# Moving an eleventh embedding feature from row gathers to one-hot table look-ups, with a short last transpose group

A Trainium2 kernel in raw Bass, reviewed for correctness before it was run.

## The reference

~~~python
import numpy as np
import jax
import jax.numpy as jnp
def _softmax(x, axis=-1):
    return jax.nn.softmax(x, axis=axis)
def _gelu(x):
    return jax.nn.gelu(x, approximate=True)
def _silu(x):
    return jax.nn.silu(x)
def _sigmoid(x):
    return jax.nn.sigmoid(x)
def _layernorm(x, axis=-1, eps=1e-05):
    m = jnp.mean(x, axis=axis, keepdims=True)
    v = jnp.var(x, axis=axis, keepdims=True)
    return (x - m) / jnp.sqrt(v + eps)
def _scatter_add(tgt, idx, src, axis=0):
    return tgt.at[idx].add(src)
def _segment_sum(src, seg, n):
    return jax.ops.segment_sum(src, seg, n)
kernel_name = 'mk_dlrm_tower_d1_rec_r8_8f63c8'
def setup_inputs(seed: int=0):
    np.random.seed(seed)
    _w = jnp.asarray
    def _rec_inputs():
        import jax
        import jax.numpy as jnp
        _tk = jax.random.key(seed)
        ids = jnp.stack([jax.random.randint(jax.random.fold_in(_tk, 200 + f), (2048,), 0, v, jnp.int32) for f, v in enumerate([1250, 1000, 1250, 12500, 1250, 1000, 125000, 1000, 1250, 1000, 12500, 1250, 1250, 1250, 1250, 1250, 1250, 1000, 1250, 1250, 1000, 1250, 1000, 12500, 1000, 1000])], axis=1)
        tbl_0 = 0.05 * jax.random.normal(jax.random.fold_in(_tk, 500 + 0), (1250, 128), jnp.float32)
        tbl_1 = 0.05 * jax.random.normal(jax.random.fold_in(_tk, 500 + 1), (1000, 128), jnp.float32)
        tbl_2 = 0.05 * jax.random.normal(jax.random.fold_in(_tk, 500 + 2), (1250, 128), jnp.float32)
        tbl_3 = 0.05 * jax.random.normal(jax.random.fold_in(_tk, 500 + 3), (12500, 128), jnp.float32)
        tbl_4 = 0.05 * jax.random.normal(jax.random.fold_in(_tk, 500 + 4), (1250, 128), jnp.float32)
        tbl_5 = 0.05 * jax.random.normal(jax.random.fold_in(_tk, 500 + 5), (1000, 128), jnp.float32)
        tbl_6 = 0.05 * jax.random.normal(jax.random.fold_in(_tk, 500 + 6), (125000, 128), jnp.float32)
        tbl_7 = 0.05 * jax.random.normal(jax.random.fold_in(_tk, 500 + 7), (1000, 128), jnp.float32)
        tbl_8 = 0.05 * jax.random.normal(jax.random.fold_in(_tk, 500 + 8), (1250, 128), jnp.float32)
        tbl_9 = 0.05 * jax.random.normal(jax.random.fold_in(_tk, 500 + 9), (1000, 128), jnp.float32)
        tbl_10 = 0.05 * jax.random.normal(jax.random.fold_in(_tk, 500 + 10), (12500, 128), jnp.float32)
        tbl_11 = 0.05 * jax.random.normal(jax.random.fold_in(_tk, 500 + 11), (1250, 128), jnp.float32)
        tbl_12 = 0.05 * jax.random.normal(jax.random.fold_in(_tk, 500 + 12), (1250, 128), jnp.float32)
        tbl_13 = 0.05 * jax.random.normal(jax.random.fold_in(_tk, 500 + 13), (1250, 128), jnp.float32)
        tbl_14 = 0.05 * jax.random.normal(jax.random.fold_in(_tk, 500 + 14), (1250, 128), jnp.float32)
        tbl_15 = 0.05 * jax.random.normal(jax.random.fold_in(_tk, 500 + 15), (1250, 128), jnp.float32)
        tbl_16 = 0.05 * jax.random.normal(jax.random.fold_in(_tk, 500 + 16), (1250, 128), jnp.float32)
        tbl_17 = 0.05 * jax.random.normal(jax.random.fold_in(_tk, 500 + 17), (1000, 128), jnp.float32)
        tbl_18 = 0.05 * jax.random.normal(jax.random.fold_in(_tk, 500 + 18), (1250, 128), jnp.float32)
        tbl_19 = 0.05 * jax.random.normal(jax.random.fold_in(_tk, 500 + 19), (1250, 128), jnp.float32)
        tbl_20 = 0.05 * jax.random.normal(jax.random.fold_in(_tk, 500 + 20), (1000, 128), jnp.float32)
        tbl_21 = 0.05 * jax.random.normal(jax.random.fold_in(_tk, 500 + 21), (1250, 128), jnp.float32)
        tbl_22 = 0.05 * jax.random.normal(jax.random.fold_in(_tk, 500 + 22), (1000, 128), jnp.float32)
        tbl_23 = 0.05 * jax.random.normal(jax.random.fold_in(_tk, 500 + 23), (12500, 128), jnp.float32)
        tbl_24 = 0.05 * jax.random.normal(jax.random.fold_in(_tk, 500 + 24), (1000, 128), jnp.float32)
        tbl_25 = 0.05 * jax.random.normal(jax.random.fold_in(_tk, 500 + 25), (1000, 128), jnp.float32)
        _rk = jax.random.fold_in(_tk, 7)
        r_dense_features = -0.000520686 + 1.00062 * jax.random.normal(jax.random.fold_in(_rk, 101), (2048, 128), jnp.float32)
        W_top1 = 0.0405887 * jax.random.normal(jax.random.fold_in(_tk, 801), (607, 512), jnp.float32)
        W_top2 = 0.0441942 * jax.random.normal(jax.random.fold_in(_tk, 802), (512, 256), jnp.float32)
        W_top3 = 0.0625 * jax.random.normal(jax.random.fold_in(_tk, 803), (256, 1), jnp.float32)
        b_top1 = jnp.zeros((512,), jnp.float32)
        b_top2 = jnp.zeros((256,), jnp.float32)
        return (r_dense_features, ids, tbl_0, tbl_1, tbl_2, tbl_3, tbl_4, tbl_5, tbl_6, tbl_7, tbl_8, tbl_9, tbl_10, tbl_11, tbl_12, tbl_13, tbl_14, tbl_15, tbl_16, tbl_17, tbl_18, tbl_19, tbl_20, tbl_21, tbl_22, tbl_23, tbl_24, tbl_25, W_top1, b_top1, W_top2, b_top2, W_top3)
    r_dense_features, ids, tbl_0, tbl_1, tbl_2, tbl_3, tbl_4, tbl_5, tbl_6, tbl_7, tbl_8, tbl_9, tbl_10, tbl_11, tbl_12, tbl_13, tbl_14, tbl_15, tbl_16, tbl_17, tbl_18, tbl_19, tbl_20, tbl_21, tbl_22, tbl_23, tbl_24, tbl_25, W_top1, b_top1, W_top2, b_top2, W_top3 = _rec_inputs()
    def _L0_rec_setup():
        import jax, jax.numpy as jnp
        import numpy as np
        F = 26
        B, D = (2048, 128)
        _IU0, _IU1 = np.triu_indices(F + 1, k=1)
        _IU0 = jnp.asarray(_IU0)
        _IU1 = jnp.asarray(_IU1)
        key = jax.random.key(seed)
        k1, k2 = jax.random.split(key)
        dense_features = jax.random.normal(k1, (B, D), dtype=jnp.float32)
        sparse_features = jax.random.normal(k2, (B, F, D), dtype=jnp.float32)
        return {'dense_features': dense_features, 'sparse_features': sparse_features}
    _L0_rec_all = _L0_rec_setup()
    _L0_rec_in = {k: v for k, v in _L0_rec_all.items() if k in ()}
    del _L0_rec_all
    return {'r_dense_features': r_dense_features, 'ids': ids, 'tbl_0': tbl_0, 'tbl_1': tbl_1, 'tbl_2': tbl_2, 'tbl_3': tbl_3, 'tbl_4': tbl_4, 'tbl_5': tbl_5, 'tbl_6': tbl_6, 'tbl_7': tbl_7, 'tbl_8': tbl_8, 'tbl_9': tbl_9, 'tbl_10': tbl_10, 'tbl_11': tbl_11, 'tbl_12': tbl_12, 'tbl_13': tbl_13, 'tbl_14': tbl_14, 'tbl_15': tbl_15, 'tbl_16': tbl_16, 'tbl_17': tbl_17, 'tbl_18': tbl_18, 'tbl_19': tbl_19, 'tbl_20': tbl_20, 'tbl_21': tbl_21, 'tbl_22': tbl_22, 'tbl_23': tbl_23, 'tbl_24': tbl_24, 'tbl_25': tbl_25, 'W_top1': W_top1, 'b_top1': b_top1, 'W_top2': W_top2, 'b_top2': b_top2, 'W_top3': W_top3}
def reference(r_dense_features, ids, tbl_0, tbl_1, tbl_2, tbl_3, tbl_4, tbl_5, tbl_6, tbl_7, tbl_8, tbl_9, tbl_10, tbl_11, tbl_12, tbl_13, tbl_14, tbl_15, tbl_16, tbl_17, tbl_18, tbl_19, tbl_20, tbl_21, tbl_22, tbl_23, tbl_24, tbl_25, W_top1, b_top1, W_top2, b_top2, W_top3):
    import jax
    import jax.numpy as jnp
    def _L0_rec_ref(dense_features, sparse_features):
        import jax, jax.numpy as jnp
        import numpy as np
        F = 26
        B, D = (2048, 128)
        _IU0, _IU1 = np.triu_indices(F + 1, k=1)
        _IU0 = jnp.asarray(_IU0)
        _IU1 = jnp.asarray(_IU1)
        combined = jnp.concatenate([dense_features[:, None, :], sparse_features], axis=1)
        interactions = jnp.einsum('bfd,bgd->bfg', combined, combined)
        interactions_flat = interactions[:, _IU0, _IU1]
        return jnp.concatenate([dense_features, interactions_flat], axis=1)
    e = jnp.stack([tbl_0[ids[:, 0]], tbl_1[ids[:, 1]], tbl_2[ids[:, 2]], tbl_3[ids[:, 3]], tbl_4[ids[:, 4]], tbl_5[ids[:, 5]], tbl_6[ids[:, 6]], tbl_7[ids[:, 7]], tbl_8[ids[:, 8]], tbl_9[ids[:, 9]], tbl_10[ids[:, 10]], tbl_11[ids[:, 11]], tbl_12[ids[:, 12]], tbl_13[ids[:, 13]], tbl_14[ids[:, 14]], tbl_15[ids[:, 15]], tbl_16[ids[:, 16]], tbl_17[ids[:, 17]], tbl_18[ids[:, 18]], tbl_19[ids[:, 19]], tbl_20[ids[:, 20]], tbl_21[ids[:, 21]], tbl_22[ids[:, 22]], tbl_23[ids[:, 23]], tbl_24[ids[:, 24]], tbl_25[ids[:, 25]]], axis=1)
    z = _L0_rec_ref(r_dense_features, e)
    z = z.reshape(z.shape[0], -1)
    h = jnp.concatenate([z, r_dense_features], axis=1)
    h = jnp.maximum(h @ W_top1 + b_top1, 0.0)
    h = jnp.maximum(h @ W_top2 + b_top2, 0.0)
    y = h @ W_top3
    return y
_drawn_inputs = setup_inputs
def setup_inputs(seed=0):
    import zlib
    import numpy as np
    out = dict(_drawn_inputs(seed))
    spreads = {'b_top1': (0.0, 0.1), 'b_top2': (0.0, 0.1)}
    factors = {}
    for name, (base, spread) in spreads.items():
        noise = np.random.default_rng([zlib.crc32(name.encode()), seed]).standard_normal(out[name].shape)
        drawn = base * np.exp(spread * noise) if base else spread * noise
        out[name] = jnp.asarray(drawn.astype(out[name].dtype))
    for name, factor in factors.items():
        out[name] = (out[name] * factor).astype(out[name].dtype)
    return out
~~~

## The kernel before

This version passed the check below.

~~~python
from contextlib import ExitStack
import numpy as np
import concourse.bass as bass
from concourse import mybir
F32, F32R, I32 = mybir.dt.float32, mybir.dt.float32r, mybir.dt.int32
ALU = mybir.AluOpType
RELU = mybir.ActivationFunctionType.Relu
P = 128
BATCH, D, FEATURES = 2048, 128, 26
TILES = BATCH // P
PER_BLOCK = 4
BLOCKS = TILES // PER_BLOCK
LAST = BLOCKS - 1
COLS = PER_BLOCK * P
PER_HALF = 2
HALF_COLS = PER_HALF * P
VECTORS = FEATURES + 1
REACH = (VECTORS - 1) // 2
PAIRS = VECTORS * REACH
H1, H2 = 512, 256
LAYER1, LAYER2 = H1 // P, H2 // P
LOOKED_UP = {0: 1250, 1: 1000, 5: 1000, 7: 1000, 9: 1000, 17: 1000, 20: 1000, 22: 1000, 24: 1000, 25: 1000}
LOOK_FEATURES = list(LOOKED_UP)
ROW_FEATURES = [f for f in range(FEATURES) if f not in LOOKED_UP]
N_ROW, N_LOOK = len(ROW_FEATURES), len(LOOK_FEATURES)
LOOKS = BLOCKS * N_LOOK
SLOT_VECTORS = [0] + [f + 1 for f in ROW_FEATURES] + [f + 1 for f in LOOK_FEATURES]
LOOK_SLOT = 1 + N_ROW
ROWS_K = 125
ROWS_SPRAY = ROWS_K - ROWS_K % 16
CHUNKS = [LOOKED_UP[f] // ROWS_K for f in LOOK_FEATURES]
TABLE_PLACES = 4
HOT_PLACES = 20
ID_PLACES = 3
LOOK_PLACES = 15
SPLIT_AHEAD = 2
HIGH, LOW = range(2)
IN_GROUP = 4
N_GROUPS = N_ROW // IN_GROUP
IN_QUAD = 4
QUADS = P // IN_QUAD
AT_ONCE = 2
SQUARE = AT_ONCE * VECTORS
HALF_P = P // AT_ONCE
SPAN = P // IN_QUAD
LOADED = VECTORS + SPAN
PER_BANK = 8
FILLS = QUADS // PER_BANK
WRAPPED = VECTORS + REACH
F_PER_K = P // REACH
K_PAIRS = F_PER_K * REACH
K_TILES = 1 + PAIRS // K_PAIRS
PAIR_SLICES = K_TILES - 1
STORES = 2 * IN_QUAD
PAIR_LOADS = PAIR_SLICES * IN_QUAD
WEIGHT_LOADS = 7
SHORT_BANKS, LOOK_BANKS, OUT_BANKS = N_GROUPS, 2, 2
UNITS = [(m, 0, COLS) for m in range(LAST)] + [(LAST, 0, HALF_COLS), (LAST, HALF_COLS, HALF_COLS + P),
                                               (LAST, HALF_COLS + P, COLS)]
STORED = [(t, PER_HALF) for t in range(0, TILES - PER_HALF, PER_HALF)] + [(TILES - 2, 1), (TILES - 1, 1)]
OUTS = LAYER1 + LAYER2 + 1
FIRST, SECOND, THIRD = range(LAYER1), range(LAYER1, LAYER1 + LAYER2), LAYER1 + LAYER2
HALVES_AFTER = [6, 5, 5, 4]
FIRST_MOVES = [(0, 8), (8, N_LOOK)]
LOOKS_BEFORE_TURN = 4
def halves(s):
    c = CHUNKS[s % N_LOOK]
    return [range(c // 2), range(c // 2, c)]
def chunks_before(s):
    return s // N_LOOK * sum(CHUNKS) + sum(CHUNKS[:s % N_LOOK])
HALF_ENDS = [chunks_before(s) + part[-1] + 1 for s in range(LOOKS) for part in halves(s)]
def look_steps(half):
    s, h = divmod(half, 2)
    part = list(halves(s)[h])
    return [("look", s, part[:2]), ("look", s, part[2:])]
def out_steps(v):
    return ([("product", v, i, k) for i in FIRST for k in range(K_TILES)]
            + [("product", v, i, k) for i in SECOND for k in range(LAYER1)] + [("third", v)])
def matmuls(step):
    return 2 * len(step[2]) if step[0] == "look" else 2
def merge(looks, outs, spread):
    at = [(spread * (i + 0.5) / len(looks), 0, i) for i in range(len(looks))]
    at += [((i + 0.5) / len(outs), 1, i) for i in range(len(outs))]
    return [(looks, outs)[which][i] for _, which, i in sorted(at)]
def work_after(t):
    m, u = divmod(t, PER_BLOCK)
    if m == LAST:
        half, one, two = out_steps(LAST), out_steps(LAST + 1), out_steps(LAST + 2)
        return [out_steps(LAST - 1)[:12], out_steps(LAST - 1)[12:-1], half[:6],
                half[6:-1] + one[:2] + half[-1:] + one[2:-1] + two[:2] + one[-1:] + two[2:]][u]
    first = (m + 1) * 2 * N_LOOK + sum(HALVES_AFTER[:u])
    looks = [step for half in range(first, first + HALVES_AFTER[u]) for step in look_steps(half)]
    outs = out_steps(m - 1)[6 * u:6 * u + 6] if m > 0 else []
    return merge(looks, outs, 0.8 if u == PER_BLOCK - 1 else 1.0)
def steps_after(t):
    ahead = [("turn", t + 1, g) for g in range(N_GROUPS) if t + 1 < TILES]
    m, u = divmod(t, PER_BLOCK)
    if m > 1 and u == 0:
        ahead = out_steps(m - 2)[-1:] + ahead
    if t == TILES - 2:
        ahead = ahead + out_steps(LAST - 1)[-1:]
    return ahead + work_after(t)
STEPS = [steps_after(t) for t in range(TILES)]
START = [step for half in range(2 * N_LOOK) for step in look_steps(half)]
START[4 * LOOKS_BEFORE_TURN:4 * LOOKS_BEFORE_TURN] = [("turn", 0, g) for g in range(N_GROUPS)]
def done_in(steps):
    ends = []
    for step in steps:
        if step[0] == "turn":
            ends.append(step)
        elif step[0] == "look" and step[2][-1] == CHUNKS[step[1] % N_LOOK] - 1:
            ends.append(("look", step[1]))
        elif step[0] == "third":
            ends.append(("out", step[1], THIRD))
        elif step[0] == "product" and step[3] == (K_TILES if step[2] in FIRST else LAYER1) - 1:
            ends.append(("out", step[1], step[2]))
    return ends
ENDS = [done_in(steps) for steps in STEPS]
def looks_in(t):
    return [end[1] for end in ENDS[t] if end[0] == "look"]
def moves_by(t):
    return sum(len(move_parts(tile)) for tile in range(t + 1))
def move_parts(t):
    m, u = divmod(t, PER_BLOCK)
    wrap = -m * N_LOOK % LOOK_PLACES
    parts = FIRST_MOVES if u == 0 else [(0, N_LOOK)]
    cut = []
    for a, b in parts:
        cut += [(a, wrap), (wrap, b)] if a < wrap < b else [(a, b)]
    return cut
def out_number(v, i):
    return v * OUTS + i
def part_of(t):
    h = next(h for h, (first, tiles) in enumerate(STORED) if first <= t < first + tiles)
    return h, t - STORED[h][0]
def unit_parts(v):
    return [h for h, (first, _) in enumerate(STORED) if unit_of(first)[0] == v]
def unit_of(t):
    m, u = divmod(t, PER_BLOCK)
    v = next(v for v, (of, a, b) in enumerate(UNITS) if of == m and a <= u * P < b)
    return v, u - UNITS[v][1] // P
def unit_tiles(v):
    return (UNITS[v][2] - UNITS[v][1]) // P
def pair_rows():
    at = {}
    for a in range(VECTORS):
        for b in range(a + 1, VECTORS):
            at[a, b] = D + len(at)
    rows = []
    for f in range(VECTORS):
        for k in range(1, REACH + 1):
            pair = SLOT_VECTORS[f], SLOT_VECTORS[(f + k) % VECTORS]
            rows.append(at[min(pair), max(pair)])
    return rows
def build(nc, dense, ids, ids_by_feature, tables, W1, b1, W2, b2, W3, y):
    with ExitStack() as ctx:
        def sb(name, shape, dt=F32):
            return ctx.enter_context(nc.sbuf_tensor(name, shape, dt))
        def sem(name):
            return ctx.enter_context(nc.semaphore(name))
        def bank(name):
            return ctx.enter_context(nc.psum_tensor(name, [P, 512], F32))
        all_ids = sb("all_ids", [P, TILES, N_ROW], I32)
        spread_ids = sb("spread_ids", [P, ID_PLACES, COLS], I32)
        rows = sb("rows", [P, 2, N_ROW, D])
        whole_table, low_table, high_table = [], [], []
        for i in range(TABLE_PLACES):
            shape = [P, max(CHUNKS[s % N_LOOK] for s in range(i, LOOKS, TABLE_PLACES)), D]
            with nc.sbuf_tensor(f"whole_table{i}", shape, F32) as whole:
                pass
            whole_table.append(whole)
            low_table.append(sb(f"low_table{i}", shape, F32R))
            high_table.append(sb(f"high_table{i}", shape, F32R))
        table_parts = [high_table, low_table]
        one_hot = sb("one_hot", [P, HOT_PLACES, COLS], F32R)
        chunk_row = {c: sb(f"chunk_row{c}", [P, c]) for c in sorted(set(CHUNKS))}
        identity = sb("identity", [P, P])
        looked_up = sb("looked_up", [P, LOOK_PLACES, COLS])
        all_combined = sb("all_combined", [P, P * VECTORS + LOADED - SQUARE])
        combined = all_combined[:, 0:P * VECTORS].rearrange("d (p v) -> d p v", v=VECTORS)
        all_dots = sb("all_dots", [P, SQUARE * PER_HALF * QUADS])
        dense_cols = sb("dense_cols", [P, 2, COLS])
        pairs = sb("pairs", [P, PAIR_SLICES, COLS])
        with nc.sbuf_tensor("w1_again", [P, H1], F32) as w1_again:
            pass
        hidden1 = sb("hidden1", [P, LAYER1, COLS])
        hidden2 = sb("hidden2", [P, LAYER2, PER_BLOCK, P])
        w1 = sb("w1", [P, K_TILES, H1])
        w2 = sb("w2", [P, LAYER1, H2])
        w3 = sb("w3", [P, LAYER2])
        bias1 = sb("bias1", [P, LAYER1])
        bias2 = sb("bias2", [P, LAYER2])
        y_sb = sb("y_sb", [P, TILES])
        block_scratch = [nc.dram_tensor(f"block_scratch{i}", (P, WRAPPED, PER_HALF * QUADS), F32).ap() for i in range(2)]
        last_scratch = [nc.dram_tensor(f"last_scratch{i}", (P, WRAPPED, STORED[2 * LAST + i][1] * QUADS), F32).ap()
                        for i in range(len(STORED) - 2 * LAST)]
        short_bank = [bank(f"short_bank{i}") for i in range(SHORT_BANKS)]
        look_bank = [bank(f"look_bank{i}") for i in range(LOOK_BANKS)]
        out_bank = [bank(f"out_bank{i}") for i in range(OUT_BANKS)]
        ids_loaded = sem("ids_loaded")
        spread_loaded = [sem(f"spread_loaded{i}") for i in range(ID_PLACES)]
        table_loaded = [sem(f"table_loaded{i}") for i in range(TABLE_PLACES)]
        table_high = sem("table_high")
        table_split = sem("table_split")
        weights_loaded = sem("weights_loaded")
        weights_folded = sem("weights_folded")
        identity_cleared = sem("identity_cleared")
        constants_ready = sem("constants_ready")
        gathered = [[sem(f"gathered{i}_{g}") for g in range(N_GROUPS)] for i in range(2)]
        dense_loaded = [sem(f"dense_loaded{i}") for i in range(2)]
        one_hot_ready = sem("one_hot_ready")
        half_done = sem("half_done")
        look_copied = sem("look_copied")
        look_moved = sem("look_moved")
        turned_done = sem("turned_done")
        even_copied = sem("even_copied")
        odd_copied = sem("odd_copied")
        dense_copied = sem("dense_copied")
        dots_done = sem("dots_done")
        dots_copied = sem("dots_copied")
        out_done = sem("out_done")
        out_copied = sem("out_copied")
        late_copied = sem("late_copied")
        scratch_stored = [sem(f"scratch_stored{i}") for i in range(5)]
        pairs_loaded = [sem(f"pairs_loaded{i}") for i in range(4)]
        y_stored = sem("y_stored")
        block = ctx.enter_context(nc.Block())
        ids_by_tile = ids.rearrange("(p t) f -> p t f", t=TILES)
        def fill_bank(b):
            return short_bank[N_GROUPS - FILLS + b]
        def group_views(t, g):
            slot = 1 + g * IN_GROUP
            return (combined[:, :, slot:slot + IN_GROUP],
                    short_bank[g][:].rearrange("d (s p) -> d p s", s=IN_GROUP))
        def landed(t, g):
            return gathered[t % 2][g], (t // 2 + 1) * 16 * IN_GROUP
        def part_stored(h):
            if h < 2 * LAST:
                return scratch_stored[h % 2], STORES * 16 * (h // 2 + 1)
            return scratch_stored[2 + h - 2 * LAST], STORES * 16
        def loaded(v):
            return pairs_loaded[max(0, v - LAST + 1)], PAIR_LOADS * len(unit_parts(v)) * 16 * (v + 1 if v < LAST else 1)
        def copied(n):
            return (out_copied, n + 1) if n < LAST * OUTS else (late_copied, n + 1 - LAST * OUTS)
        def dots_of(h):
            first, tiles = STORED[h]
            at = first % PER_HALF * SQUARE * QUADS
            return all_dots[:, at:at + SQUARE * tiles * QUADS].rearrange("p (c q) -> p c q", c=SQUARE)
        def scratch_of(h):
            return block_scratch[h % 2] if h < 2 * LAST else last_scratch[h - 2 * LAST]
        def store_dots(h, j):
            to, of = scratch_of(h)[j * SPAN:(j + 1) * SPAN], dots_of(h)
            row, c = j // AT_ONCE * HALF_P + j % AT_ONCE * VECTORS, j % AT_ONCE * VECTORS
            return [(to[:, 1:VECTORS, :], of[row:row + SPAN, c + 1:c + VECTORS, :]),
                    (to[:, VECTORS:WRAPPED, :], of[row:row + SPAN, c:c + REACH, :])]
        def load_pairs(v, h, k, j):
            first, tiles = STORED[h]
            u = first - UNITS[v][0] * PER_BLOCK - UNITS[v][1] // P
            to = pairs[0:K_PAIRS, k, UNITS[v][1]:UNITS[v][2]].rearrange("p (j q) -> p j q", j=IN_QUAD)
            step = WRAPPED + 1
            at = step * F_PER_K * k + 1
            of = scratch_of(h)[j * SPAN:(j + 1) * SPAN].rearrange("f g q -> (f g) q")[at:at + step * F_PER_K]
            of = of.rearrange("(f k) q -> f k q", k=step)[:, 0:REACH]
            return to[:, j, u * QUADS:(u + tiles) * QUADS], of
        def bias_and_place(v, i):
            m, a, b = UNITS[v]
            of = out_bank[out_number(v, i) % OUT_BANKS]
            if i in FIRST:
                return bias1[:, i:i + 1], hidden1[:, i, a:b], of[:, 0:b - a]
            o = i - LAYER1
            return (bias2[:, o:o + 1],
                    hidden2[:, o, a // P:b // P, :].rearrange("h u (i j) -> h j u i", j=IN_QUAD),
                    of[:, 0:b - a].rearrange("h (j u i) -> h j u i", j=IN_QUAD, u=unit_tiles(v)))
        def result_and_place(v):
            m, a, b = UNITS[v]
            return (y_sb[:, m * PER_BLOCK + a // P:m * PER_BLOCK + b // P],
                    out_bank[out_number(v, THIRD) % OUT_BANKS][:, a // P:b // P])
        @block.sync
        def _(sp):
            def load_dense(m):
                if m > 1:
                    sp.wait_ge(out_done, out_number(m - 2, LAYER1))
                    sp.wait_ge(dense_copied, (m - 1) * PER_BLOCK)
                sp.dma_start(dense_cols[:, m % 2, :], dense[:, m * COLS:(m + 1) * COLS]).then_inc(dense_loaded[m % 2], 16)
            def load_ids(s):
                m, n = divmod(s, N_LOOK)
                i = s % ID_PLACES
                sp.dma_start(spread_ids[:, i, :], ids_by_feature[m:m + 1, n, :].to_broadcast([P, COLS])).then_inc(
                    spread_loaded[i], 16)
            def load_table(s):
                n, i = s % N_LOOK, s % TABLE_PLACES
                t = tables[LOOK_FEATURES[n]].rearrange("(p c) d -> p c d", c=CHUNKS[n])
                for a, b in ((0, ROWS_SPRAY), (ROWS_SPRAY, ROWS_K)):
                    sp.dma_start(whole_table[i][a:b, 0:CHUNKS[n], :], t[a:b]).then_inc(table_loaded[i], 16)
            def load_ahead(s):
                if s + ID_PLACES < LOOKS:
                    sp.wait_ge(one_hot_ready, 2 * (s + 1))
                    load_ids(s + ID_PLACES)
                if s + TABLE_PLACES < LOOKS:
                    sp.wait_ge(half_done, 2 * (s + 1))
                    load_table(s + TABLE_PLACES)
            def load_weights():
                sp.dma_start(w1[:, 0, :], W1[0:D, :]).then_inc(weights_loaded, 16)
                sp.dma_start(w1_again[:], W1[D + PAIRS:D + PAIRS + D, :]).then_inc(weights_loaded, 16)
                sp.dma_start(w1[0:K_PAIRS, 1:K_TILES, :],
                             W1[D:D + PAIRS, :].rearrange("(k p) n -> p k n", p=K_PAIRS)).then_inc(weights_loaded, 16)
                sp.dma_start(w2[:], W2.rearrange("(k p) n -> p k n", p=P)).then_inc(weights_loaded, 16)
                with nc.allow_non_contiguous_dma(reason="a few hundred words of biases, once"):
                    sp.dma_start(w3[:], W3.rearrange("(k p) o -> p (k o)", p=P)).then_inc(weights_loaded, 16)
                    sp.dma_start(bias1[:], b1.rearrange("(k p) -> p k", p=P)).then_inc(weights_loaded, 16)
                    sp.dma_start(bias2[:], b2.rearrange("(k p) -> p k", p=P)).then_inc(weights_loaded, 16)
            def store_part(h, samples):
                sp.wait_ge(dots_copied, sum(STORED[h]) * FILLS)
                if h > 1 and h % 2 == 0 and h < 2 * LAST:
                    sp.wait_ge(*loaded(h // 2 - 1))
                for j in samples:
                    for to, of in store_dots(h, j):
                        sp.dma_start(to, of).then_inc(part_stored(h)[0], 16)
            def load_part(h, samples):
                v = unit_of(STORED[h][0])[0]
                sp.wait_ge(*part_stored(h))
                if v > 0:
                    sp.wait_ge(out_done, out_number(UNITS[v][0] - 1, LAYER1))
                for j in samples:
                    for k in range(PAIR_SLICES):
                        to, of = load_pairs(v, h, k, j)
                        sp.dma_start(to, of).then_inc(loaded(v)[0], 16)
            sp.dma_start(all_ids[:], ids_by_tile).then_inc(ids_loaded, 16)
            for s in range(ID_PLACES):
                load_ids(s)
                load_table(s)
            for s in range(ID_PLACES, TABLE_PLACES):
                load_table(s)
            load_dense(0)
            load_dense(1)
            for s in range(N_LOOK):
                load_ahead(s)
            load_weights()
            for t in range(TILES):
                m, u = divmod(t, PER_BLOCK)
                looks = looks_in(t)
                last = t == TILES - 1
                ends = [h for h, part in enumerate(STORED) if t + 1 == sum(part)]
                for h in ends:
                    if h % 2 == 1 and h < 2 * LAST:
                        load_part(h - 1, range(IN_QUAD))
                    store_part(h, range(IN_QUAD // 2) if last else range(IN_QUAD))
                for s in looks[:1]:
                    load_ahead(s)
                for h in ends:
                    if h % 2 == 1 or h >= 2 * LAST:
                        load_part(h, range(IN_QUAD // 2) if last else range(IN_QUAD))
                for s in looks[1:]:
                    load_ahead(s)
                if u == PER_BLOCK - 2 and m > 0 and m + 1 < BLOCKS:
                    load_dense(m + 1)
            sp.wait_ge(*copied(LAST * OUTS - 1))
            sp.wait_ge(*copied(len(UNITS) * OUTS - 1))
            sp.dma_start(y.rearrange("(p t) o -> p (t o)", t=TILES), y_sb[:]).then_inc(y_stored, 16)
            sp.wait_ge(y_stored, 16)
        @block.gpsimd
        def _(pool):
            def gather(t):
                for slot in range(N_ROW):
                    nc.gpsimd.indirect_dma_start(
                        rows[:, t % 2, slot, :], None, tables[ROW_FEATURES[slot]][:, :],
                        bass.IndirectOffsetOnAxis(ap=all_ids[:, t, slot:slot + 1], axis=0)).then_inc(
                            gathered[t % 2][slot // IN_GROUP], 16)
            nc.gpsimd.memset(identity[:], 0.0).then_inc(identity_cleared, 1)
            nc.gpsimd.memset(all_combined[:, P * VECTORS:], 0.0).then_inc(constants_ready, 1)
            for c in chunk_row:
                nc.gpsimd.iota(chunk_row[c][:], pattern=[[1, c]], base=0, channel_multiplier=c,
                               allow_small_or_imprecise_dtypes=True).then_inc(constants_ready, 1)
            pool.wait_ge(identity_cleared, 1)
            nc.gpsimd.affine_select(out=identity[:], in_=identity[:], compare_op=ALU.not_equal, fill=1.0, base=0,
                                    pattern=[[-1, P]], channel_multiplier=1).then_inc(constants_ready, 1)
            pool.wait_ge(ids_loaded, 16)
            gather(0)
            gather(1)
            for t in range(TILES - 2):
                pool.wait_ge(turned_done, (t + 1) * N_GROUPS)
                gather(t + 2)
        @block.tensor
        def _(pe):
            def look_up(s, chunks):
                c_all = CHUNKS[s % N_LOOK]
                if chunks[0] == 0:
                    if s >= LOOK_BANKS:
                        pe.wait_ge(look_copied, s - LOOK_BANKS + 1)
                    pe.wait_ge(table_split, s + 1)
                h = int(chunks[0] >= c_all // 2)
                pe.wait_ge(one_hot_ready, 2 * s + h + 1)
                for c in chunks:
                    for part in (HIGH, LOW):
                        last = nc.tensor.matmul(look_bank[s % LOOK_BANKS][:], table_parts[part][s % TABLE_PLACES][0:ROWS_K, c, :],
                                                one_hot[0:ROWS_K, (chunks_before(s) + c) % HOT_PLACES, :],
                                                start=(c == 0 and part == HIGH), stop=(c == c_all - 1 and part == LOW))
                if chunks[-1] in (c_all // 2 - 1, c_all - 1):
                    last.then_inc(half_done, 1)
            def out_use(v, i):
                return out_bank[out_number(v, i) % OUT_BANKS]
            def wait_for_bank(v, i):
                if out_number(v, i) >= OUT_BANKS:
                    pe.wait_ge(*copied(out_number(v, i) - OUT_BANKS))
            def product(v, i, k):
                m, a, b = UNITS[v]
                if k == 0:
                    wait_for_bank(v, i)
                if i in FIRST:
                    if i == 0 and k == 0:
                        pe.wait_ge(weights_folded, 1)
                        pe.wait_ge(dense_loaded[m % 2], (m // 2 + 1) * 16)
                    if i == 0 and k == 1:
                        pe.wait_ge(*loaded(v))
                    rows_k, last_k = (P if k == 0 else K_PAIRS), K_TILES - 1
                    weight = w1[0:rows_k, k, i * P:(i + 1) * P]
                    of = dense_cols[:, m % 2, a:b] if k == 0 else pairs[0:K_PAIRS, k - 1, a:b]
                else:
                    o, last_k = i - LAYER1, LAYER1 - 1
                    pe.wait_ge(*copied(out_number(v, k)))
                    weight, of = w2[:, k, o * P:(o + 1) * P], hidden1[:, k, a:b]
                last = nc.tensor.matmul(out_use(v, i)[:, 0:b - a], weight, of, start=(k == 0), stop=(k == last_k))
                if k == last_k:
                    last.then_inc(out_done, 1)
            def third(v):
                m, a, b = UNITS[v]
                wait_for_bank(v, THIRD)
                pe.wait_ge(*copied(out_number(v, THIRD) - 1))
                for u in range(a // P, b // P):
                    for k in range(LAYER2):
                        last = nc.tensor.matmul(out_use(v, THIRD)[:, u:u + 1], hidden2[:, k, u, :], w3[:, k:k + 1],
                                                start=(k == 0), stop=(k == LAYER2 - 1))
                last.then_inc(out_done, 1)
            def turn_group(t, g):
                if t > 0 and g >= N_GROUPS - FILLS:
                    pe.wait_ge(dots_copied, t * FILLS - N_GROUPS + g + 1)
                if t == 0 and g == 0:
                    pe.wait_ge(constants_ready, 2 + len(chunk_row))
                pe.wait_ge(*landed(t, g))
                for q in range(IN_GROUP):
                    last = nc.tensor.transpose(short_bank[g][:, q * P:(q + 1) * P], rows[:, t % 2, g * IN_GROUP + q, :],
                                               identity[:])
                last.then_inc(turned_done, 1)
            def dot_tile(t):
                pe.wait_ge(even_copied, (t + 1) * N_GROUPS // 2)
                pe.wait_ge(odd_copied, (t + 1) * N_GROUPS // 2)
                pe.wait_ge(dense_copied, t + 1)
                pe.wait_ge(look_moved, moves_by(t))
                for b in range(FILLS):
                    for q in range(PER_BANK):
                        for j in range(0, IN_QUAD, AT_ONCE):
                            at = ((b * PER_BANK + q) * IN_QUAD + j) * VECTORS
                            row = j // AT_ONCE * HALF_P
                            last = nc.tensor.matmul(fill_bank(b)[row:row + LOADED, q * SQUARE:(q + 1) * SQUARE],
                                                    all_combined[:, at:at + LOADED], all_combined[:, at:at + SQUARE],
                                                    start=True, stop=True)
                    last.then_inc(dots_done, 1)
            def work(steps):
                for kind, *of in steps:
                    if kind == "look":
                        look_up(*of)
                    elif kind == "product":
                        product(*of)
                    elif kind == "third":
                        third(*of)
                    else:
                        turn_group(*of)
            work(START)
            for t in range(TILES):
                dot_tile(t)
                work(STEPS[t])
        @block.scalar
        def _(act):
            def high_part(s):
                if s >= LOOKS:
                    return
                i, c = s % TABLE_PLACES, CHUNKS[s % N_LOOK]
                if s >= TABLE_PLACES:
                    act.wait_ge(half_done, 2 * (s - TABLE_PLACES + 1))
                act.wait_ge(table_loaded[i], (s // TABLE_PLACES + 1) * 32)
                nc.scalar.copy(high_table[i][0:ROWS_K, 0:c, :], whole_table[i][0:ROWS_K, 0:c, :]).then_inc(table_high, 1)
            def copy_look(s):
                if s >= LOOK_PLACES:
                    act.wait_ge(look_moved, moves_by((s - LOOK_PLACES) // N_LOOK * PER_BLOCK + PER_BLOCK - 1))
                act.wait_ge(half_done, 2 * (s + 1))
                nc.scalar.copy(looked_up[:, s % LOOK_PLACES, :], look_bank[s % LOOK_BANKS][:]).then_inc(look_copied, 1)
            def wait_for_tile(t):
                if t > 0:
                    act.wait_ge(dots_done, t * FILLS)
            def move_looks(t, of_part):
                m, u = divmod(t, PER_BLOCK)
                for a, b in move_parts(t):
                    if u == 0 and not of_part[0] <= a < of_part[1]:
                        continue
                    s = m * N_LOOK + a
                    act.wait_ge(look_copied, m * N_LOOK + b)
                    wait_for_tile(t)
                    place = s % LOOK_PLACES
                    nc.scalar.copy(combined[:, :, LOOK_SLOT + a:LOOK_SLOT + b],
                                   looked_up[:, place:place + b - a, u * P:(u + 1) * P].rearrange("d n p -> d p n")).then_inc(
                                       look_moved, 1)
            def copy_dense(t):
                m, u = divmod(t, PER_BLOCK)
                v, place = unit_of(t)
                _, a, b = UNITS[v]
                act.wait_ge(dense_loaded[m % 2], (m // 2 + 1) * 16)
                wait_for_tile(t)
                nc.scalar.copy(
                    combined[:, :, 0].rearrange("d (i j) -> d j i", j=IN_QUAD),
                    dense_cols[:, m % 2, a:b].rearrange("d (j u i) -> d u j i", j=IN_QUAD, u=unit_tiles(v))[:, place]).then_inc(
                        dense_copied, 1)
            def copy_group(t, g):
                act.wait_ge(turned_done, t * N_GROUPS + g + 1)
                wait_for_tile(t)
                to, of = group_views(t, g)
                nc.scalar.copy(to, of).then_inc(odd_copied, 1)
            def copy_dots(t, b):
                h, place = part_of(t)
                if h > 0 and place == 0 and b == 0:
                    act.wait_ge(*part_stored(min(h - 1, 2 * LAST)))
                act.wait_ge(dots_done, t * FILLS + b + 1)
                at = place * QUADS + b * PER_BANK
                nc.scalar.copy(dots_of(h)[:, :, at:at + PER_BANK],
                               fill_bank(b)[:, 0:PER_BANK * SQUARE].rearrange("p (q c) -> p c q", q=PER_BANK)).then_inc(
                                   dots_copied, 1)
            def copy_out(v, i):
                if (v, i) == (0, 0):
                    act.wait_ge(weights_loaded, WEIGHT_LOADS * 16)
                act.wait_ge(out_done, out_number(v, i) + 1)
                if i == THIRD:
                    to, of = result_and_place(v)
                    nc.scalar.copy(to, of).then_inc(out_copied, 1)
                else:
                    bias, to, of = bias_and_place(v, i)
                    nc.scalar.activation(to, of, RELU, bias=bias).then_inc(out_copied, 1)
            def copy_ends(ends):
                for kind, *of in ends:
                    if kind == "turn":
                        t, g = of
                        if g % 2 == 1:
                            copy_group(t, g)
                        if g == N_GROUPS - 1 and t > 0:
                            move_looks(t, FIRST_MOVES[0])
                    elif kind == "look":
                        s, = of
                        copy_look(s)
                        m, n = divmod(s, N_LOOK)
                        if m == 0 and n == FIRST_MOVES[0][1] - 1:
                            move_looks(0, FIRST_MOVES[0])
                        if n == N_LOOK - 1:
                            move_looks(m * PER_BLOCK, FIRST_MOVES[1])
                        high_part(s + SPLIT_AHEAD)
                    elif of[0] < LAST:
                        copy_out(*of)
            for s in range(SPLIT_AHEAD):
                high_part(s)
            start = done_in(START)
            copy_ends(start[:LOOKS_BEFORE_TURN])
            copy_dense(0)
            copy_ends(start[LOOKS_BEFORE_TURN:])
            for t in range(TILES):
                for b in range(FILLS):
                    copy_dots(t, b)
                if t + 1 < TILES:
                    copy_dense(t + 1)
                    copy_ends(ENDS[t])
            v, h = len(UNITS) - 1, len(STORED) - 1
            act.wait_ge(dots_copied, TILES * FILLS)
            for j in range(IN_QUAD // 2, IN_QUAD):
                for to, of in store_dots(h, j):
                    nc.scalar.dma_start(to, of).then_inc(part_stored(h)[0], 16)
            act.wait_ge(*part_stored(h))
            act.wait_ge(out_done, out_number(LAST - 1, LAYER1))
            for j in range(IN_QUAD // 2, IN_QUAD):
                for k in range(PAIR_SLICES):
                    to, of = load_pairs(v, h, k, j)
                    nc.scalar.dma_start(to, of).then_inc(loaded(v)[0], 16)
        @block.vector
        def _(dve):
            def split_table(s):
                i, c = s % TABLE_PLACES, CHUNKS[s % N_LOOK]
                dve.wait_ge(table_high, s + 1)
                nc.vector.tensor_tensor(low_table[i][0:ROWS_K, 0:c, :], whole_table[i][0:ROWS_K, 0:c, :],
                                        high_table[i][0:ROWS_K, 0:c, :], ALU.subtract).then_inc(table_split, 1)
            def make_half(half):
                s, h = divmod(half, 2)
                c_all = CHUNKS[s % N_LOOK]
                if h == 0:
                    dve.wait_ge(spread_loaded[s % ID_PLACES], (s // ID_PLACES + 1) * 16)
                if HALF_ENDS[half] > HOT_PLACES:
                    last_read = HALF_ENDS[half] - 1 - HOT_PLACES
                    dve.wait_ge(half_done, 1 + next(i for i, end in enumerate(HALF_ENDS) if last_read < end))
                for c in halves(s)[h]:
                    to, of = one_hot[:, (chunks_before(s) + c) % HOT_PLACES, :], spread_ids[:, s % ID_PLACES, :]
                    row = chunk_row[c_all][:, c:c + 1]
                    if s < N_LOOK:
                        last = nc.vector.tensor_scalar(to, of, row, None, ALU.is_equal)
                    else:
                        last = nc.vector.tensor_tensor(to, of, row.to_broadcast([P, COLS]), ALU.is_equal)
                last.then_inc(one_hot_ready, 1)
                if h == 1:
                    split_table(s)
            def copy_group(t, g):
                dve.wait_ge(turned_done, t * N_GROUPS + g + 1)
                if t > 0:
                    dve.wait_ge(dots_done, t * FILLS)
                to, of = group_views(t, g)
                nc.vector.tensor_copy(to, of).then_inc(even_copied, 1)
            def copy_out(v, i):
                dve.wait_ge(out_done, out_number(v, i) + 1)
                if i == THIRD:
                    to, of = result_and_place(v)
                    nc.vector.tensor_copy(to, of).then_inc(late_copied, 1)
                else:
                    bias, to, of = bias_and_place(v, i)
                    nc.vector.tensor_scalar(to, of, bias, 0.0, ALU.add, ALU.max).then_inc(late_copied, 1)
            def make(made, count):
                for half in range(made, min(made + count, 2 * LOOKS)):
                    make_half(half)
                return min(made + count, 2 * LOOKS)
            dve.wait_ge(constants_ready, 2 + len(chunk_row))
            made = make(0, 2 * LOOKS_BEFORE_TURN + 2)
            for g in range(0, N_GROUPS, 2):
                copy_group(0, g)
            made = make(made, 2 * N_LOOK - made + 4)
            dve.wait_ge(weights_loaded, WEIGHT_LOADS * 16)
            nc.vector.tensor_tensor(w1[:, 0, :], w1[:, 0, :], w1_again[:], ALU.add).then_inc(weights_folded, 1)
            for t in range(LAST * PER_BLOCK):
                for g in range(0, N_GROUPS, 2):
                    copy_group(t + 1, g)
                made = make(made, HALVES_AFTER[t % PER_BLOCK])
            for t in range(LAST * PER_BLOCK, TILES):
                if t + 1 < TILES:
                    for g in range(0, N_GROUPS, 2):
                        copy_group(t + 1, g)
                for kind, *of in ENDS[t]:
                    if kind == "out" and of[0] >= LAST:
                        copy_out(*of)
_INS = (['r_dense_features', 'ids'] + [f'tbl_{i}' for i in range(FEATURES)]
        + ['W_top1', 'b_top1', 'W_top2', 'b_top2', 'W_top3'])
def kernel(**inputs):
    import concourse.bacc as bacc
    from concourse.bass_utils import run_bass_kernel_spmd as run
    nc = bacc.Bacc("TRN2", target_bir_lowering=False, num_devices=1)
    order = list(range(D)) + pair_rows() + list(range(D + PAIRS, D + PAIRS + D))
    arrays, args = {}, {}
    for name in _INS:
        a = np.asarray(inputs[name])
        if name == 'W_top1':
            a = a[np.array(order)]
        if name == 'ids':
            a = a[:, ROW_FEATURES]
        if name == 'r_dense_features':
            a = a.reshape(QUADS, IN_QUAD, TILES, D)
            columns = []
            for m, first, last in UNITS:
                t = a[:, :, m * PER_BLOCK + first // P:m * PER_BLOCK + last // P, :]
                columns.append(t.transpose(3, 1, 2, 0).reshape(D, last - first))
            a = np.concatenate(columns, axis=1)
        a = np.ascontiguousarray(a)
        arrays["in_" + name] = a
        args[name] = nc.dram_tensor("in_" + name, a.shape, mybir.dt.from_np(a.dtype), kind="ExternalInput").ap()
    a = np.asarray(inputs['ids'])[:, LOOK_FEATURES].reshape(P, BLOCKS, PER_BLOCK, N_LOOK)
    a = np.ascontiguousarray(a.transpose(1, 3, 2, 0).reshape(BLOCKS, N_LOOK, COLS))
    arrays["in_ids_by_feature"] = a
    by_feature = nc.dram_tensor("in_ids_by_feature", a.shape, mybir.dt.from_np(a.dtype), kind="ExternalInput").ap()
    y = nc.dram_tensor("out_y", (BATCH, 1), F32, kind="ExternalOutput").ap()
    build(nc, args['r_dense_features'], args['ids'], by_feature, [args[f'tbl_{i}'] for i in range(FEATURES)],
          args['W_top1'], args['b_top1'], args['W_top2'], args['b_top2'], args['W_top3'], y)
    return run(nc, [arrays], core_ids=[0]).results[0]["out_y"]
~~~

## The change

Feature 2, a 1250-row table, joins the features fetched by one-hot matmuls, so each tile issues 15 indirect row gathers instead of 16. The last transpose group therefore holds three rows, and `GROUP_ROWS` carries that count into the transposes, the gather semaphore counts and the copy views. `LOOK_PLACES` and `HALVES_AFTER` are retuned so that the 22 look-up halves of a block still spread over its four tiles and the ring of looked-up columns is reused in time.

~~~diff
--- before.py
+++ after.py
@@ -18,9 +18,10 @@
 REACH = (VECTORS - 1) // 2
 PAIRS = VECTORS * REACH
 H1, H2 = 512, 256
 LAYER1, LAYER2 = H1 // P, H2 // P
-LOOKED_UP = {0: 1250, 1: 1000, 5: 1000, 7: 1000, 9: 1000, 17: 1000, 20: 1000, 22: 1000, 24: 1000, 25: 1000}
+LOOKED_UP = {0: 1250, 1: 1000, 5: 1000, 7: 1000, 9: 1000, 17: 1000, 20: 1000, 22: 1000, 24: 1000, 25: 1000,
+             2: 1250}
 LOOK_FEATURES = list(LOOKED_UP)
 ROW_FEATURES = [f for f in range(FEATURES) if f not in LOOKED_UP]
 N_ROW, N_LOOK = len(ROW_FEATURES), len(LOOK_FEATURES)
 LOOKS = BLOCKS * N_LOOK
@@ -31,13 +32,14 @@
 CHUNKS = [LOOKED_UP[f] // ROWS_K for f in LOOK_FEATURES]
 TABLE_PLACES = 4
 HOT_PLACES = 20
 ID_PLACES = 3
-LOOK_PLACES = 15
+LOOK_PLACES = 17
 SPLIT_AHEAD = 2
 HIGH, LOW = range(2)
 IN_GROUP = 4
-N_GROUPS = N_ROW // IN_GROUP
+N_GROUPS = -(-N_ROW // IN_GROUP)
+GROUP_ROWS = [min(IN_GROUP, N_ROW - g * IN_GROUP) for g in range(N_GROUPS)]
 IN_QUAD = 4
 QUADS = P // IN_QUAD
 AT_ONCE = 2
 SQUARE = AT_ONCE * VECTORS
@@ -59,9 +61,9 @@
                                                (LAST, HALF_COLS + P, COLS)]
 STORED = [(t, PER_HALF) for t in range(0, TILES - PER_HALF, PER_HALF)] + [(TILES - 2, 1), (TILES - 1, 1)]
 OUTS = LAYER1 + LAYER2 + 1
 FIRST, SECOND, THIRD = range(LAYER1), range(LAYER1, LAYER1 + LAYER2), LAYER1 + LAYER2
-HALVES_AFTER = [6, 5, 5, 4]
+HALVES_AFTER = [6, 6, 5, 5]
 FIRST_MOVES = [(0, 8), (8, N_LOOK)]
 LOOKS_BEFORE_TURN = 4
 def halves(s):
     c = CHUNKS[s % N_LOOK]
@@ -229,12 +231,12 @@
         def fill_bank(b):
             return short_bank[N_GROUPS - FILLS + b]
         def group_views(t, g):
             slot = 1 + g * IN_GROUP
-            return (combined[:, :, slot:slot + IN_GROUP],
-                    short_bank[g][:].rearrange("d (s p) -> d p s", s=IN_GROUP))
+            return (combined[:, :, slot:slot + GROUP_ROWS[g]],
+                    short_bank[g][:, 0:GROUP_ROWS[g] * P].rearrange("d (s p) -> d p s", s=GROUP_ROWS[g]))
         def landed(t, g):
-            return gathered[t % 2][g], (t // 2 + 1) * 16 * IN_GROUP
+            return gathered[t % 2][g], (t // 2 + 1) * 16 * GROUP_ROWS[g]
         def part_stored(h):
             if h < 2 * LAST:
                 return scratch_stored[h % 2], STORES * 16 * (h // 2 + 1)
             return scratch_stored[2 + h - 2 * LAST], STORES * 16
@@ -436,9 +438,9 @@
                     pe.wait_ge(dots_copied, t * FILLS - N_GROUPS + g + 1)
                 if t == 0 and g == 0:
                     pe.wait_ge(constants_ready, 2 + len(chunk_row))
                 pe.wait_ge(*landed(t, g))
-                for q in range(IN_GROUP):
+                for q in range(GROUP_ROWS[g]):
                     last = nc.tensor.transpose(short_bank[g][:, q * P:(q + 1) * P], rows[:, t % 2, g * IN_GROUP + q, :],
                                                identity[:])
                 last.then_inc(turned_done, 1)
             def dot_tile(t):
~~~

## The check

The check is the build for the chip, then a run in the instruction-level simulator with its race detector on. The run must end, and the outputs must be finite and agree with the reference within bounds. The ways it can end:

A. it passes
B. a data race: two accesses to the same memory (SBUF, PSUM or DRAM) that nothing orders, a PSUM bank conflict among them
C. a semaphore race: a wait that different increments can meet, or an increment or clear that is not ordered with a wait and can change what the wait sees
D. deadlock or hang: instructions wait on each other for ever, whether the build finds the cycle, the simulator stops, or the run times out
E. NaN or inf turns up in an output or on the way
F. wrong values: finite, but they differ from the reference by more than the check allows
G. a read of memory that was never written or still holds another tile's data, or an access out of bounds
H. the build refuses the kernel: no space, an operand or instruction that the hardware rules do not allow, or a check of the builder such as low-precision accumulation
I. the chip stops the program with an error

## The review, before the run

**Derived sizes.** `N_ROW` = 15, `N_LOOK` = 11, `LOOKS` = 44, `GROUP_ROWS` = [4, 4, 4, 3]. `LOOK_SLOT` = 16. Group 3 fills slots 13–15 and the looks fill 16–26, so `combined` is covered without overlap. `pair_rows` follows `SLOT_VECTORS`. Table 2 has 1250 = 125 × 10 rows, which suits `load_table`.

**SBUF.** All four table places now see a 10-chunk feature, which adds 4 KiB. `looked_up` adds 4 KiB, and `rows` and `all_ids` shrink by about 1 KiB. The total is about 202,400 bytes per partition, against roughly 212,992 usable according to the Trainium skill's SBUF page. It fits.

**Gather counts.** Slots 12–14 increment `gathered[..][3]`, 48 per tile. `landed` waits for `(t // 2 + 1) * 16 * GROUP_ROWS[g]`. They match.

**Look ring.** `HALVES_AFTER` sums to 22. Look 17 is the first to reuse a place, and it ends in `ENDS[2]`, after the turn of tile 3 has issued that tile's moves on the same engine. Looks 28 and 39 fall in `ENDS[6]` and `ENDS[10]` in the same way. The wraps are 6 (m=1), none (m=2) and 1 (m=3), and every slice stays within 17 places. `FIRST_MOVES[0]` needs n = 0..7, and 17 halves are done by then. Safe.

**One-hot ring.** The two 10-chunk features are now adjacent across blocks. DVE runs four halves ahead, at most 20 chunks, which exactly fits `HOT_PLACES`. Making half k waits for half k−4 at the latest, which PE reaches without DVE's next trip. No cycle.

**Tables and ids.** `high_part(s + 2)` needs `load_ahead(s - 2)`. For the third look of an odd tile that load sits in the same SP trip, behind `store_part`. The `dots_copied` value that `store_part` waits for is reached before ACT enters `ENDS[t]`. No cycle.

**PSUM banks: least trusted.** `FILLS` = 4 = `N_GROUPS`, so `fill_bank(3)` is `short_bank[3]`, which serves both the transposes of group 3 and the dots of fill 3.

- A dot matmul writes `fill_bank(b)[row:row + LOADED, ...]` with `LOADED` = 59 and row 0 or 64. That covers partitions 0–58 and 64–122.
- `copy_dots` reads `fill_bank(b)[:, 0:PER_BANK * SQUARE]`: all 128 partitions, columns 0–431.
- Partitions 59–63 and 123–127 hold data only because the transposes wrote them.

Four transposes used to write columns 0–511 on all partitions. Group 3 now runs `for q in range(GROUP_ROWS[g])`, three transposes, covering columns 0–383. Nothing else writes this bank.

At `copy_dots(0, 3)` columns 384–431 of those ten partitions have therefore never been written. They belong to q = 7, which spans columns 378–431. Banks 0–2 still get four transposes and are sound.

The simulator fills unwritten memory with NaN, so this ScalarE copy reads NaN and writes it into `all_dots` rows 59–63 and 123–127.

`store_dots` takes rows 0–31, 27–58, 64–95 and 91–122, so the NaN never reaches `y`. The numbers in the output would be right. Whether the run fails depends on the simulator objecting to a NaN midway. The existing memset of the five tail columns of `all_combined` protects output rows that nothing later loads, which suggests that it does object.

**Ordering of that bank.** Turns wait on `dots_copied`, and dots wait on `even_copied` and `odd_copied`. There is no race or bank conflict. Only initialisation is missing.

**Numerics.** The high/low split and the one-hot products are unchanged in form. Ids up to 1249 are exact in fp32.

Chances: A 13%, B 2%, C 1%, D 4%, E 41%, F 2%, G 31%, H 5%, I 1%.

Forecast: E

## The result

The version read memory that it had not written, or went out of bounds.

~~~text
RuntimeError: Attempt to read data for psum tensor short_bank3 (id: 4) accessed memory that's partially uninitialized
~~~

## The repair

A later version passed the same check. Against the failing version:

~~~diff
--- before.py
+++ after.py
@@ -442,6 +442,8 @@
                 for q in range(GROUP_ROWS[g]):
                     last = nc.tensor.transpose(short_bank[g][:, q * P:(q + 1) * P], rows[:, t % 2, g * IN_GROUP + q, :],
                                                identity[:])
+                for q in range(GROUP_ROWS[g], IN_GROUP if t == 0 else 0):
+                    last = nc.tensor.transpose(short_bank[g][:, q * P:(q + 1) * P], identity[:], identity[:])
                 last.then_inc(turned_done, 1)
             def dot_tile(t):
                 pe.wait_ge(even_copied, (t + 1) * N_GROUPS // 2)
~~~

## Why

**The fault.** The error names `short_bank3`. That bank has two jobs. `QUADS` is 32 and `PER_BANK` is 8, so `FILLS` is 4. `N_GROUPS` is also 4, so `short_bank[N_GROUPS - FILLS + b]` makes `fill_bank(3)` the same bank as `short_bank[3]`. It receives the transposes of group 3 and then the dot products of fill 3.

The dots never cover the whole bank. Each matmul writes `fill_bank(b)[row:row + LOADED, q * SQUARE:(q + 1) * SQUARE]`. `LOADED` is 27 + 32 = 59, and `row` is 0 or 64. Partitions 0–58 and 64–122 are written; 59–63 and 123–127 are not.

The reader takes everything. `copy_dots` reads `fill_bank(b)[:, 0:PER_BANK * SQUARE]`, which is 128 partitions by 8 × 54 = 432 columns. The ten uncovered partitions were readable only because the transposes had written them earlier.

With four transposes of 128 columns each, group 3 used to write columns 0–511 on all partitions. `N_ROW` is now 15, so `GROUP_ROWS[3]` is 3. The loop `for q in range(GROUP_ROWS[g])` writes columns 0–383 only. Columns 384–431 of partitions 59–63 and 123–127 then have no writer: 48 columns on ten partitions.

**Order of events.** For tile 0, group 3 is transposed and `copy_group(0, 3)` reads the bank through `group_views`. That view was narrowed to `0:GROUP_ROWS[g] * P`, or columns 0–383, so this read is fully written. `dot_tile(0)` then writes its 59-partition stripes. `copy_dots(0, 3)` is the next reader and the first to touch the missing cells. Most of its operand is written, which fits "partially uninitialized".

The message names the tensor, not the instruction. `copy_dots(0, 3)` follows from these two being the bank's only readers. Banks 0–2 still get four transposes each.

**The repair.** Both lines that add the second loop matter. `range(GROUP_ROWS[g], IN_GROUP if t == 0 else 0)` is `range(3, 4)` for group 3 at tile 0. It is empty for full groups and for every later tile. The added transpose of `identity` writes columns 384–511 on all 128 partitions. Once is enough, because nothing unwrites the bank afterwards.

The order holds. `turn_group(0, 0)` has already waited for `constants_ready`, so `identity` exists. `turned_done` is now incremented on the added transpose, which is the last of the group. The dots come later, behind `odd_copied`.

This removes the uninitialised read, but no output value depended on it. The ten partitions land in `all_dots` rows 59–63 and 123–127. `store_dots` sends out rows 0–31, 27–58, 64–95 and 91–122, so the filler is never stored. The repair supplies defined bytes to a copy that is wider than its useful data. Narrowing the copy to the written partitions would attack the other end (not run).

**Unrelated lines.** The longer `LOOKED_UP`, `LOOK_PLACES`, `HALVES_AFTER` and the `landed` count have no direct part, beyond the eleventh feature making the last group short. The repaired version passes with all of them unchanged.

## On a chip

On a chip this would most likely do no harm. By the Trainium skill's PSUM page, unwritten PSUM holds zeros in a fresh process or what an earlier kernel left, and the code shows that those ten rows of `all_dots` are never stored. No chip run is shown.

## The review in hindsight

The review named the cause and chose another letter. It set the 59-partition dots beside the 128-partition `copy_dots` read, found columns 384–431 of partitions 59–63 and 123–127 without a writer, and pointed at `copy_dots(0, 3)`. The run agrees on the bank, and the rest follows from the code.

The step that went wrong is "this ScalarE copy reads NaN and writes it into `all_dots`", followed by "Whether the run fails depends on the simulator objecting to a NaN midway." It assumed that the read would go through and that the first complaint would be about the value. The run refused the read itself. The review had already said "Only initialisation is missing", which is the description of G. The read comes before any NaN can be stored, and the check that fired is one on the read.

The supporting argument was also weak. The `memset` of the tail of `all_combined` guards against an unwritten read just as much as against a NaN, so it could not decide between the two letters.

The review's finding that the values never reach `y` agrees with `store_dots`. Its clearances of the rings, counts and space are consistent with the repaired version passing.

## What to carry to other kernels

When a change shortens a write into a buffer with two uses, list every reader of that buffer and compare its full partition and column range with the union of all writes ordered before it. A wide read may have been legal only because an unrelated earlier write happened to cover its unused corners. In this run the simulator stopped at such a read of PSUM although the missing bytes feed nothing, so count an unwritten PSUM read as an uninitialised read rather than as a NaN downstream.
